# A change to a kernel

A Trainium2 kernel in raw Bass. Each change is traced through the code before it is run; then its result is given, and at the end why.

## The reference

~~~python
import numpy as np
import jax
import jax.numpy as jnp
def _softmax(x, axis=-1):
    return jax.nn.softmax(x, axis=axis)
def _gelu(x):
    return jax.nn.gelu(x, approximate=True)
def _silu(x):
    return jax.nn.silu(x)
def _sigmoid(x):
    return jax.nn.sigmoid(x)
def _layernorm(x, axis=-1, eps=1e-05):
    m = jnp.mean(x, axis=axis, keepdims=True)
    v = jnp.var(x, axis=axis, keepdims=True)
    return (x - m) / jnp.sqrt(v + eps)
def _scatter_add(tgt, idx, src, axis=0):
    return tgt.at[idx].add(src)
def _segment_sum(src, seg, n):
    return jax.ops.segment_sum(src, seg, n)
kernel_name = 'mk_adj_preln_d1_adj_r2_48ab88'
def setup_inputs(seed: int=0):
    np.random.seed(seed)
    _w = jnp.asarray
    def _rec_inputs():
        import jax
        import jax.numpy as jnp
        _gk = jax.random.key(seed)
        x = -0.0005207 + 1.001 * jax.random.normal(jax.random.fold_in(_gk, 1), (8192, 128), jnp.float32)
        _w = (1.0 + jnp.arange(8192, dtype=jnp.float32)) ** (-0.5)
        _w = _w / _w.mean()
        _pij = jnp.clip(0.00195312 * _w[:, None] * _w[None, :], 0.0, 1.0)
        _a = jax.random.uniform(jax.random.fold_in(_gk, 2), (8192, 8192)) < _pij
        adj = _a.astype(jnp.int32)
        return (x, adj)
    x, adj = _rec_inputs()
    def _L0_gnn_setup():
        import jax, jax.numpy as jnp
        import numpy as np
        ALPHA = 0.2
        NEG_INF = -9000000000000000.0
        key = jax.random.key(seed)
        k1, k2, k3, k4 = jax.random.split(key, 4)
        N, F_in, F_out = (4096, 128, 128)
        x = jax.random.normal(k1, (N, F_in), dtype=jnp.float32)
        adj = jax.random.randint(k2, (N, N), 0, 2, dtype=jnp.int32)
        W = jax.random.normal(k3, (F_in, F_out), dtype=jnp.float32) * (1.0 / np.sqrt(F_in))
        a = jax.random.normal(k4, (2 * F_out, 1), dtype=jnp.float32) * 0.05
        return {'x': x, 'adj': adj, 'W': W, 'a': a}
    _L0_gnn_all = _L0_gnn_setup()
    _L0_gnn_in = {k: v for k, v in _L0_gnn_all.items() if k in ('W', 'a')}
    del _L0_gnn_all
    return {'x': x, 'adj': adj, 'L0_gnn_W': _L0_gnn_in['W'], 'L0_gnn_a': _L0_gnn_in['a']}
def reference(x, adj, L0_gnn_W, L0_gnn_a):
    import jax
    import jax.numpy as jnp
    def _L0_gnn_ref(x, adj, W, a):
        import jax, jax.numpy as jnp
        import numpy as np
        ALPHA = 0.2
        NEG_INF = -9000000000000000.0
        h = x @ W
        F_out = h.shape[1]
        a1 = a[:F_out, 0]
        a2 = a[F_out:, 0]
        s1 = h @ a1
        s2 = h @ a2
        e = jax.nn.leaky_relu(s1[:, None] + s2[None, :], negative_slope=ALPHA)
        scores = jnp.where(adj > 0, e, NEG_INF)
        attention = jax.nn.softmax(scores, axis=1)
        h_prime = attention @ h
        return jax.nn.elu(h_prime)
    h = jnp.maximum(_layernorm(x, axis=-1), 0.0)
    x = x + _L0_gnn_ref(h, adj, L0_gnn_W, L0_gnn_a)
    return x
_drawn_inputs = setup_inputs
def setup_inputs(seed=0):
    import zlib
    import numpy as np
    out = dict(_drawn_inputs(seed))
    spreads = {}
    factors = {}
    for name, (base, spread) in spreads.items():
        noise = np.random.default_rng([zlib.crc32(name.encode()), seed]).standard_normal(out[name].shape)
        drawn = base * np.exp(spread * noise) if base else spread * noise
        out[name] = jnp.asarray(drawn.astype(out[name].dtype))
    for name, factor in factors.items():
        out[name] = (out[name] * factor).astype(out[name].dtype)
    return out
~~~

## The kernel

This version passes the check below. Parts that the changes do not touch are left out, as marked.

~~~python
import concourse.bass as bass
from concourse import mybir
from contextlib import ExitStack
dt = mybir.dt
ALU = mybir.AluOpType
ACT = mybir.ActivationFunctionType
AX = mybir.AxisListType
RMAX = bass.bass_isa.ReduceOp.max
ALPHA = 0.2
EPS = 1e-5
PLUS, MINUS = 0x20, 0x10
NOEDGE = PLUS | MINUS
PLUS4, MINUS4 = PLUS * 0x01010101, MINUS * 0x01010101
MINUS_RESCALE = 4.0
FP16_TOP = 32768.0
def build(nc, x, adj, W, a, out):
    N, F = x.shape
    P = 128
    NB = N // P
    NQ = 4
    QC = N // NQ
    NH = 2
    CC = QC // NH
    NS = 4
    NT = CC // 128
    NK = 4
    NJ = NH * NT * NK
    NI = NB // 2
    CH = 2 * NH
# ... lines 30 to 37 stand in the diff
    with ctx:
        def sb(name, shape, d):
            return ctx.enter_context(nc.sbuf_tensor(name, shape, d))
        def bank(name):
            return ctx.enter_context(nc.psum_tensor(name, [P, 512], f32))
        def sem(name):
            return ctx.enter_context(nc.semaphore(name))
        raw = sb("raw", [P, CH * NS * CC], dt.int32)
        noedge = sb("noedge", [P, NH, NS * CC], dt.uint8)
        code = sb("code", [P, NH, NS * CC], dt.int8)
        minus = sb("minus", [P, NH, NS * CW], u32)
        plus = sb("plus", [P, NH, NS * CW], u32)
        uv = sb("uv", [P, NJ, 4 * R], f16)
        s2row = sb("s2row", [P, QC], f32)
# ... lines 52 to 56 left out
        mean_h = sb("mean_h", [P, F], f32)
        scaled_plus = sb("scaled_plus", [P, 2, 2 * R], f32)
        both = sb("both", [P, 2, 2 * R], f32)
        sums = sb("sums", [P, 2, R], f32)
        empty = sb("empty", [P, 2], f32)
        den = sb("den", [P, 2], f32)
# ... lines 63 to 107 stand in the diff
        ones_ready = sem("ones_ready")
        weights_step = sem("weights_step")
        pe_weights = sem("pe_weights")
        bound_root = sem("bound_root")
        stats_step = sem("stats_step")
        var_ready = sem("var_ready")
# ... lines 114 to 122 stand in the diff
        s2_copied = sem("s2_copied")
        s2_step = sem("s2_step")
        s2max_ready = sem("s2max_ready")
        bexp_ready = sem("bexp_ready")
# ... lines 127 to 134 stand in the diff
        noedge_dve = sem("noedge_dve")
        noedge_act = sem("noedge_act")
# ... lines 137 to 139 left out
        masks_ready = sem("masks_ready")
        chunk_summed = sem("chunk_summed")
# ... lines 142 to 149 left out
        result_stored = sem("result_stored")
        FINISH_STEPS = 10
# ... lines 152 to 175 stand in the diff
                for q in range(CH):
                    sp.wait_ge(noedge_dve, CH * n + q - CH + 1)
                    sp.wait_ge(noedge_act, CH * n + q - CH + 1)
                    load_adj(sp, n, q, (0, 1))
            load_iteration(1)
            with sp.Fori(2, NI) as n:
                load_iteration(n)
                sp.wait_ge(result_ready, n - 1)
                sp.dma_start(out_tiles[:, bass.ds(2 * n - 4, 2), :], result[:, :, :])\
                    .then_inc(result_stored, 16)
                sp.dma_start(xres[:, :, :], x_tiles[:, bass.ds(2 * n - 2, 2), :]).then_inc(xres_landed, 16)
            sp.wait_ge(result_ready, NI - 1)
            sp.dma_start(out_tiles[:, NB - 4:NB - 2, :], result[:, :, :]).then_inc(result_stored, 16)
            sp.dma_start(xres[:, :, :], x_tiles[:, NB - 2:NB, :]).then_inc(xres_landed, 16)
            sp.wait_ge(result_ready, NI)
            sp.dma_start(out_tiles[:, NB - 2:NB, :], result[:, :, :]).then_inc(result_stored, 16)
            sp.wait_ge(result_stored, 16 * NI)
        @block.gpsimd
        def _(pool):
            pool.memset(ident[:, :], 0.0).then_inc(ident_ready, 1)
            pool.wait_ge(ident_ready, 1)
            pool.affine_select(out=ident[:, :], in_=ident[:, :], compare_op=ALU.not_equal, fill=1.0,
                               base=0, pattern=[[-1, P]], channel_multiplier=1).then_inc(ident_ready, 1)
            pool.wait_ge(ident_ready, 2)
# ... lines 200 to 232 stand in the diff
                    load_adj(act, *load, (2, 3))
# ... lines 234 to 251 stand in the diff
            def fetch_factors(pair):
                act.activation(a_now[:, :], a_plus[:, bass.ds(2 * pair, 2)], ACT.Copy)\
                    .then_inc(pair_factors, 1)
# ... lines 255 to 314 stand in the diff
                chunk(n, 0, load=(n, 2))
                fetch_factors(n - 1)
                scale_plus(n - 1, 0)
                chunk(n, 1, load=(n, 3))
                chunk(n, 2, load=None if last else (n + 1, 0))
# ... lines 320 to 325 left out
            act.wait_ge(plus_scaled, NB - 2)
# ... lines 327 to 331 left out
        def _(dve):
            dve.memset(ones[:, :], 1.0).then_inc(ones_ready, 1)
# ... lines 334 to 349 stand in the diff
                step[0] += 1
# ... lines 351 to 360 stand in the diff
                dve.tensor_tensor(ln[:, 3, part], mean_e, mean_o, ALU.add)
                dve.tensor_tensor(ln[:, 4, part], mean_e, mean_o, ALU.subtract)
                after(dve.tensor_tensor(ln[:, 5, part], m2_e, m2_o, ALU.add))
                dve.tensor_scalar(ln[:, 0, part], ln[:, 3, part], 0.5, None, ALU.mult)
                dve.tensor_scalar(ln[:, 5, part], ln[:, 5, part], 1.0 / F, EPS, ALU.mult, ALU.add)
# ... lines 366 to 456 stand in the diff
                dve.scalar_tensor_tensor(both[:, par, :], acc_minus[par][:, 0:2 * R], a_minus[:, bass.ds(b, 1)],
                                         scaled_plus[:, par, :], ALU.mult, ALU.add).then_inc(both_added, 1)
                dve.wait_ge(both_added, b + 1)
                dve.tensor_tensor(sums[:, par, :], both[:, par, 0:R], both[:, par, R:2 * R],
                                  ALU.add).then_inc(sums_ready, 1)
            def finish(pair):
                base = FINISH_STEPS * pair
                dve.wait_ge(sums_ready, 2 * pair + 2)
                dve.tensor_scalar(empty[:, :], sums[:, :, F], 0.0, None, ALU.is_equal).then_inc(finish_step, 1)
                dve.scalar_tensor_tensor(den[:, :], sums[:, :, F], 0.0, sums[:, :, F],
                                         ALU.is_equal, ALU.add).then_inc(finish_step, 1)
# ... lines 468 to 470 left out
                dve.tensor_scalar(rscale[:, :], rden[:, :], h_bound[:, :], None, ALU.mult).then_inc(finish_step, 1)
                dve.wait_ge(finish_step, base + 4)
                for par in range(2):
                    dve.tensor_scalar(fallback[:, par, :], mean_h[:, :], empty[:, par:par + 1], None,
                                      ALU.mult).then_inc(finish_step, 1)
                dve.wait_ge(finish_step, base + 6)
                for par in range(2):
                    ins = dve.scalar_tensor_tensor(y[:, par, :], sums[:, par, 0:F], rscale[:, par:par + 1],
                                                   fallback[:, par, :], ALU.mult, ALU.add)
                ins.then_inc(finish_step, 1)
                dve.wait_ge(finish_step, base + 7)
                dve.tensor_scalar(ymin[:, :, :], y[:, :, :], 0.0, None, ALU.min).then_inc(finish_step, 1)
            def finish_elu(pair):
                base = FINISH_STEPS * pair
                dve.wait_ge(elu_exp, pair + 1)
                dve.tensor_scalar(yexp[:, :, :], yexp[:, :, :], -1.0, None, ALU.add).then_inc(finish_step, 1)
                dve.wait_ge(finish_step, base + 9)
                dve.scalar_tensor_tensor(elu1[:, :, :], y[:, :, :], 0.0, yexp[:, :, :],
                                         ALU.max, ALU.add).then_inc(finish_step, 1)
                dve.wait_ge(finish_step, base + 10)
                dve.wait_ge(xres_landed, 16 * pair + 16)
            def put_result(pair, first=False):
                if not first:
                    dve.wait_ge(result_stored, 16 * pair)
                dve.tensor_tensor(result[:, :, :], elu1[:, :, :], xres[:, :, :], ALU.add)\
                    .then_inc(result_ready, 1)
            def scaled_factors(groups):
                for gr in groups:
                    dve.wait_ge(h_mm, gr + 1)
                    if gr >= 2:
                        dve.wait_ge(low_ready, 2 * gr - 2)
                    h4 = work[gr % 4][:, :].rearrange("p (k f) -> p k f", k=NK)
                    for w in range(2):
# ... lines 504 to 523 stand in the diff
                finish_elu(n - 1)
                put_result(n - 1, first=first)
                add_minus(2 * n, 0)
            iteration(1, first=True)
# ... lines 528 to 533 left out
        @block.tensor
        def _(pe):
# ... lines 536 to 613 stand in the diff
                        pe.wait_ge(both_added, 2 * n + q // NH - 1)
                    chunk(n, q)
# ... lines 616 to 631 left out
~~~

## The check

Each version is built for the chip and then run in the instruction-level simulator with its race detector on. The run must end, and the outputs must be finite and agree with the reference within bounds. A version can fail by a data race, a semaphore race, a deadlock, NaN or inf, wrong values, a read of memory that it has not written, or a refusal by the build. The simulator fills memory that was never written with NaN and refuses most reads of bytes that still belong to an earlier tile. The race detector takes semaphore waits and drains, with what follows from them, as order. Queue order serves between TensorE's matmuls and transposes, except in the row-tile case below; on another engine it does not order a compute instruction's write after an earlier compute instruction's read, whatever the distance. It also counts as data races, when nothing orders them, two engines on one PSUM bank and 32-partition quadrant, reads included; two matmuls from different row tiles of one tiling mode into one bank and quadrant; and two Pool instructions in which different Q7 cores both read or both write the same 16 partitions, the cores being counted from each operand's start partition. A wait on an engine's compute instruction covers its earlier compute instructions. Most reads of SBUF or PSUM bytes last written under another tensor's name are refused, padding included.

## Change 1, to the kernel above

~~~diff
--- before.py
+++ after.py
@@ -30,8 +30,11 @@
     R = F + 1
     CW = CC // 4
     G = NJ // NK
+    XP = 4
+    GP = G // XP
     f32, f16, u32 = dt.float32, dt.float16, dt.uint32
     x_tiles = x.rearrange("(b p) f -> p b f", p=P)
+    x_quarters = x.rearrange("(g m p) f -> g p m f", g=NQ, p=P)
     out_tiles = out.rearrange("(b p) f -> p b f", p=P)
     adj_view = adj.rearrange("(b s a) (g h c) -> g h a b s c", s=NS, a=32, g=NQ, h=NH)
     ctx = ExitStack()
@@ -63,45 +66,55 @@
         rden = sb("rden", [P, 2], f32)
         rscale = sb("rscale", [P, 2], f32)
         ident = sb("ident", [P, P], f32)
-        sel = sb("sel", [P, NS, NQ, 32], f32)
         ones = sb("ones", [P, P], f32)
         w_sb = sb("w_sb", [P, F], f32)
         w_t = sb("w_t", [P, F], f32)
         w_sq = sb("w_sq", [P, F], f32)
         a_sb = sb("a_sb", [P, 2], f32)
-        wa = sb("wa", [P, 2], f32)
         wa2_rep = sb("wa2_rep", [P, 32], f32)
-        stats = sb("stats", [P, NB, 6], f32)
-        ln = sb("ln", [P, 8, NB], f32)
-        colsum = sb("colsum", [P, 16], f32)
+        colsum = sb("colsum", [P, G], f32)
         colmean = sb("colmean", [P, 1], f32)
         colmean_rep = sb("colmean_rep", [P, P], f32)
         s1col = sb("s1col", [P, NB], f32)
-        small = sb("small", [P, 8], f32)
+        small = sb("small", [P, 12], f32)
+        wa1_row = sb("wa1_row", [P, F], f32)
+        a1_rep = sb("a1_rep", [P, P], f32)
+        hn_t_high = sb("hn_t_high", [P, G // 2, NK * P], f32)
         bexp = sb("bexp", [P, 2, NJ], f32)
         bscaled = sb("bscaled", [P, 2, NJ], f32)
         zmax = sb("zmax", [P, 3, NB], f32)
-        hn = sb("hn", [P, 2, 4, F], f32)
-        hn_set = sb("hn_set", [P, 4, 4 * P], f32)
-        uv32 = sb("uv32", [P, 2, 2, 4, F], f32)
+        hn = sb("hn", [P, 4, NQ, F], f32)
         slot_words = NS * CC
         raw_slot = [raw[:, q * slot_words:(q + 1) * slot_words].rearrange("p (s c) -> p s c", s=NS)
                     for q in range(CH)]
-        x_sb = uv[:, :, :].rearrange("p j c -> p (j c)")[:, 0:2 * NB * F].bitcast(f32)\
-            .rearrange("p (b f) -> p b f", f=F)
-        hn_t = raw[:, 2 * slot_words:2 * slot_words + N].bitcast(f32)
+        uv_flat = uv[:, :, :].rearrange("p j c -> p (j c)")
+        x_sb = uv_flat[:, 0:2 * NB * F].bitcast(f32).rearrange("p (m g f) -> p m g f", g=NQ, f=F)
+        low_start = 3 * NJ // 4 * 4 * R
+        hn_t_low = uv_flat[:, low_start:low_start + N].bitcast(f32).rearrange("p (m n) -> p m n", n=NK * P)
+        hn_t = [hn_t_low[:, m, :] for m in range(G // 2)] + [hn_t_high[:, m, :] for m in range(G // 2)]
+        uv32 = hn[:, :, :, :].rearrange("p (i w) k f -> p i w k f", w=2)
+        fallback, y, ymin, yexp, elu1, xres, result = [
+            hn[:, i // 2, 2 * (i % 2):2 * (i % 2) + 2, :] for i in range(7)]
+        early = noedge[:, :, :].rearrange("p i c -> p (i c)").bitcast(f32)
+        s1_terms = early[:, 0:NQ * F].rearrange("p (g f) -> p g f", f=F)
+        sel = early[:, NQ * F:2 * NQ * F].rearrange("p (s g a) -> p s g a", s=NS, g=NQ)
+        ln = early[:, 2 * NQ * F:2 * NQ * F + 8 * NB].rearrange("p (i b) -> p i b", b=NB)
+        stats = early[:, 2 * NQ * F + 8 * NB:2 * NQ * F + 14 * NB].rearrange("p (b i) -> p b i", i=6)
+        s1_half = uv_flat[:, low_start - 2 * NQ * 64:low_start].bitcast(f32).rearrange("p (g f) -> p g f", f=64)
+        s1_folded = code[:, :, :].rearrange("p i c -> p (i c)").bitcast(f32)\
+            .rearrange("p (m g f) -> p m g f", m=G, g=NQ)
         s2_turned = plus[:, :, :].rearrange("p h c -> p (h c)").bitcast(f32)\
             .rearrange("p (j a) -> p j a", a=32)
-        fallback, y, ymin, yexp, elu1, xres, result = [
-            uv32[:, i // 4, i // 2 % 2, 2 * (i % 2):2 * (i % 2) + 2, :] for i in range(7)]
         noedge_words = [noedge[:, h, :].bitcast(u32) for h in range(NH)]
         code_words = [code[:, h, :].bitcast(u32) for h in range(NH)]
         acc_plus = [bank(f"acc_plus{i}") for i in range(2)]
         acc_minus = [bank(f"acc_minus{i}") for i in range(2)]
         work = [bank(f"work{i}") for i in range(4)]
-        s1_ps, s1b_ps, mean_ps = acc_plus[0], acc_plus[1], acc_minus[0]
-        misc_ps = work[2]
-        x_landed = [sem(f"x_landed{i}") for i in range(4)]
+        s2_ps = acc_plus
+        s1b_ps = acc_minus[0][:, 0:NS * NB]
+        mean_ps = acc_minus[0][:, NS * NB:NS * NB + F]
+        misc_ps = acc_minus[1]
+        x_landed = [sem(f"x_landed{i}") for i in range(XP)]
         w_landed = sem("w_landed")
         adj_landed = [sem(f"adj_landed{q}") for q in range(CH)]
         ident_ready = sem("ident_ready")
@@ -114,9 +127,10 @@
         root_ready = sem("root_ready")
         hn_ready = sem("hn_ready")
         turned = sem("turned")
-        relu_done = sem("relu_done")
-        s1_mm = sem("s1_mm")
-        s1_copied = sem("s1_copied")
+        evac_dve = sem("evac_dve")
+        evac_act = sem("evac_act")
+        s1_step = sem("s1_step")
+        s1_summed = sem("s1_summed")
         s1b_mm = sem("s1b_mm")
         s1bias_ready = sem("s1bias_ready")
         s2_mm = sem("s2_mm")
@@ -127,8 +141,11 @@
         aexp_ready = sem("aexp_ready")
         mean_step = sem("mean_step")
         mean_mm = sem("mean_mm")
+        rstd_ready = sem("rstd_ready")
+        s2_part = sem("s2_part")
+        bscaled_ready = sem("bscaled_ready")
+        den_ready = sem("den_ready")
         h_mm = sem("h_mm")
-        set_ready = sem("set_ready")
         uv32_ready = sem("uv32_ready")
         high_ready = sem("high_ready")
         low_ready = sem("low_ready")
@@ -152,24 +169,31 @@
         S_ACT = 1
         S_DVE = NS - S_ACT
         block = ctx.enter_context(nc.Block())
+        def parity(n, q):
+            return q % 2 if isinstance(n, int) and n == 0 else q // NH
+        def half(n, q):
+            return q // 2 if isinstance(n, int) and n == 0 else q % NH
         def load_adj(eng, n, q, quarters):
-            b = 2 * n + q // NH
             for g in quarters:
                 eng.dma_start(raw_slot[q][32 * g:32 * g + 32, :, :],
-                              adj_view[g, q % NH, :, b, :, :]).then_inc(adj_landed[q], 16)
+                              adj_view[g, half(n, q), :, 2 * n + parity(n, q), :, :]).then_inc(adj_landed[q], 16)
+        def load_x(eng, i, quarters):
+            for g in quarters:
+                eng.dma_start(x_sb[:, GP * i:GP * (i + 1), g, :], x_quarters[g, :, GP * i:GP * (i + 1), :])\
+                    .then_inc(x_landed[i], 16)
+        def by_set(group):
+            return group.rearrange("f (k g b) -> f k g b", k=NK, g=NQ)
+        def by_node(bank_):
+            return bank_[:, :].rearrange("f (g b k) -> f k g b", g=NQ, k=NK)
         @block.sync
         def _(sp):
             sp.dma_start(w_sb[:, :], W).then_inc(w_landed, 16)
             for i in range(2):
                 sp.dma_start(a_sb[:, i:i + 1], a[i * F:(i + 1) * F, :]).then_inc(w_landed, 16)
-            for i in range(4):
-                part = slice(i * NB // 4, (i + 1) * NB // 4)
-                sp.dma_start(x_sb[:, part, :], x_tiles[:, part, :]).then_inc(x_landed[i], 16)
-            load_adj(sp, 0, 0, (0, 1))
-            load_adj(sp, 0, 1, (0, 1))
-            sp.wait_ge(set_ready, G)
-            load_adj(sp, 0, 2, (0, 1))
-            load_adj(sp, 0, 3, (0, 1))
+            for i in range(XP):
+                load_x(sp, i, (0, 1))
+            for q in range(CH):
+                load_adj(sp, 0, q, (0, 1))
             sp.wait_ge(low_ready, 2 * G)
             sp.dma_start(xres[:, :, :], x_tiles[:, 0:2, :]).then_inc(xres_landed, 16)
             def load_iteration(n):
@@ -200,33 +224,32 @@
             for s in range(NS):
                 for g in range(NQ):
                     pool.tensor_copy(sel[:, s, g, :], ident[:, 32 * s:32 * s + 32]).then_inc(ident_ready, 1)
-            def low_parts(gr):
-                pool.wait_ge(high_ready, 2 * gr + 2)
+            pool.wait_ge(weights_step, 6)
+            for gr in range(G):
+                pool.wait_ge(hn_ready, gr + 1)
+                if gr:
+                    pool.wait_ge(s1_step, 3 * gr)
+                row = wa1_row[:, :].rearrange("p (o f) -> p o f", o=1).to_broadcast([P, NQ, F])
+                pool.tensor_tensor(s1_terms[:, :, :], hn[:, gr % 4, :, :], row, ALU.mult).then_inc(s1_step, 1)
+                pool.wait_ge(s1_step, 3 * gr + 1)
+                pool.tensor_tensor(s1_half[:, :, :], s1_terms[:, :, 0:64], s1_terms[:, :, 64:128], ALU.add)\
+                    .then_inc(s1_step, 1)
+                pool.wait_ge(s1_step, 3 * gr + 2)
+                pool.tensor_tensor(s1_folded[:, gr, :, :], s1_half[:, :, 0:32], s1_half[:, :, 32:64], ALU.add)\
+                    .then_inc(s1_step, 1)
+            pool.wait_ge(s2_step, 1)
+            pool.partition_all_reduce(small[:, 1:2], small[:, 0:1], P, RMAX).then_inc(s2max_ready, 1)
+            for gr in range(G):
                 for w in range(2):
+                    pool.wait_ge(high_ready, 2 * gr + w + 1)
                     lo = uv[:, NK * gr:NK * gr + NK, 2 * R * w + R:2 * R * w + R + F]
                     hi = uv[:, NK * gr:NK * gr + NK, 2 * R * w:2 * R * w + F]
                     pool.tensor_tensor(lo, uv32[:, gr % 2, w, :, :], hi, ALU.subtract).then_inc(low_ready, 1)
-            by_set = hn_t.rearrange("f (g m b k) -> f m k g b", g=NQ, b=32, k=NK)
-            pool.wait_ge(relu_done, 16)
-            for gr in range(G):
-                if gr >= 4:
-                    pool.wait_ge(h_mm, gr - 3)
-                for k in range(NK):
-                    ins = pool.tensor_copy(hn_set[:, gr % 4, P * k:P * (k + 1)].rearrange("f (g b) -> f g b", g=NQ),
-                                           by_set[:, gr, k, :, :])
-                ins.then_inc(set_ready, 1)
-                if gr == 3:
-                    pool.wait_ge(s2_step, 1)
-                    pool.partition_all_reduce(small[:, 1:2], small[:, 0:1], P, RMAX).then_inc(s2max_ready, 1)
-                if gr >= 4:
-                    low_parts(gr - 4)
-            for gr in range(G - 4, G):
-                low_parts(gr)
         @block.scalar
         def _(act):
             def chunk(n, q, load=None, first=False):
                 c = CH * n + q
-                h = q % NH
+                h, slot = half(n, q), q % 2
                 if load is not None:
                     act.wait_ge(noedge_dve, c - 1)
                     act.wait_ge(noedge_act, c - 1)
@@ -234,18 +257,19 @@
                 act.wait_ge(adj_landed[q], 64 * n + 64)
                 if not first:
                     act.wait_ge(code_turned, c - 1)
-                act.activation(noedge[:, h, S_DVE * CC:].bitcast(dt.int8),
+                act.activation(noedge[:, slot, S_DVE * CC:].bitcast(dt.int8),
                                raw_slot[q][:, S_DVE:, :].rearrange("p s c -> p (s c)"),
                                ACT.Sign, scale=2.0, bias=small[:, 7:8]).then_inc(noedge_act, 1)
                 for s in range(NS):
-                    ins = act.activation(code[:, h, s * CC:(s + 1) * CC], s2row[:, h * CC:(h + 1) * CC],
+                    ins = act.activation(code[:, slot, s * CC:(s + 1) * CC], s2row[:, h * CC:(h + 1) * CC],
                                          ACT.Sign, bias=s1bias_at(n, q, s))
                 ins.then_inc(signs_ready, 1)
             def s1bias_at(n, q, s):
-                b = 2 * n + q // NH
+                b = 2 * n + parity(n, q)
                 return s1bias[:, bass.ds(b, 1), s:s + 1].rearrange("p b s -> p (b s)")
             def scale_plus(pair, par):
-                act.wait_ge(chunk_summed, CH * pair + NH * par + NH)
+                first = isinstance(pair, int) and pair == 0
+                act.wait_ge(chunk_summed, CH * pair + (3 + par if first else NH * par + NH))
                 act.wait_ge(pair_factors, pair + 1)
                 act.activation(scaled_plus[:, par, :], acc_plus[par][:, 0:2 * R], ACT.Copy,
                                scale=a_now[:, par:par + 1]).then_inc(plus_scaled, 1)
@@ -255,60 +279,74 @@
             def elu_exponential(pair):
                 act.wait_ge(finish_step, FINISH_STEPS * pair + 8)
                 act.activation(yexp[:, :, :], ymin[:, :, :], ACT.Exp).then_inc(elu_exp, 1)
-            load_adj(act, 0, 0, (2, 3))
-            load_adj(act, 0, 1, (2, 3))
-            act.wait_ge(weights_step, 4)
+            for i in range(XP):
+                load_x(act, i, (2, 3))
+            for q in range(CH):
+                load_adj(act, 0, q, (2, 3))
+            act.wait_ge(weights_step, 5)
             act.activation(small[:, 3:4], small[:, 2:3], ACT.Sqrt, scale=float(F)).then_inc(bound_root, 1)
             def root(i):
-                part = slice(i * NB // 4, (i + 1) * NB // 4)
+                part = slice(i * NB // XP, (i + 1) * NB // XP)
                 act.wait_ge(var_ready, i + 1)
                 act.activation(ln[:, 2, part], ln[:, 1, part], ACT.Sqrt).then_inc(root_ready, 1)
-            def relu(i):
-                for gr in range(4 * i, 4 * i + 4):
-                    act.wait_ge(turned, gr + 1)
-                    act.activation(hn_t[:, 4 * P * gr:4 * P * (gr + 1)], work[gr % 2][:, :], ACT.Relu,
-                                   accum_out=colsum[:, gr:gr + 1]).then_inc(relu_done, 1)
+            def normalise(gr):
+                act.wait_ge(rstd_ready, gr // GP + 1)
+                if gr >= 4:
+                    act.wait_ge(turned, gr - 3)
+                    act.wait_ge(s1_step, 3 * gr - 11)
+                for g in range(NQ):
+                    b = NQ * gr + g
+                    ins = act.activation(hn[:, gr % 4, g, :], x_sb[:, gr, g, :], ACT.Relu,
+                                         scale=ln[:, 7, b:b + 1], bias=ln[:, 3, b:b + 1])
+                ins.then_inc(hn_ready, 1)
+            def evacuate(gr):
+                act.wait_ge(turned, gr + 1)
+                act.activation(by_set(hn_t[gr]), by_node(work[gr % 4]), ACT.Copy,
+                               accum_out=colsum[:, gr:gr + 1]).then_inc(evac_act, 1)
+            def s2_rows(i):
+                act.wait_ge(s2_mm, i + 1)
+                act.activation(s2row[:, 512 * i:512 * (i + 1)].rearrange("p (m b k) -> p m k b", k=NK, b=32),
+                               s2_ps[i % 2][:, :].rearrange("p (m k b) -> p m k b", k=NK, b=32),
+                               ACT.Copy).then_inc(s2_copied, 1)
             root(0)
-            root(1)
-            relu(0)
-            root(2)
-            relu(1)
-            root(3)
-            relu(2)
-            relu(3)
+            for gr in range(G):
+                normalise(gr)
+                if gr % GP == GP - 2 and gr // GP + 1 < XP:
+                    root(gr // GP + 1)
+                if gr >= 2 and gr % 2:
+                    evacuate(gr - 2)
+            evacuate(G - 1)
             for i in range(4):
-                act.wait_ge(s2_mm, i + 1)
-                act.activation(s2row[:, 512 * i:512 * (i + 1)], work[i % 2][:, :], ACT.Copy).then_inc(s2_copied, 1)
-            act.wait_ge(s2_step, 4)
+                s2_rows(i)
+            act.wait_ge(s2_step, 3)
             act.activation(bexp[:, 0, :], s2_turned[:, :, 0], ACT.Exp, bias=small[:, 4:5]).then_inc(bexp_ready, 1)
             act.activation(bexp[:, 1, :], s2_turned[:, :, 0], ACT.Exp, bias=small[:, 5:6],
                            scale=ALPHA).then_inc(bexp_ready, 1)
             act.wait_ge(s1bias_ready, 2)
-            chunk(0, 0, first=True)
             def high_parts(groups):
                 for gr in groups:
                     for w in range(2):
                         act.wait_ge(uv32_ready, 2 * gr + w + 1)
                         act.activation(uv[:, NK * gr:NK * gr + NK, 2 * R * w:2 * R * w + F],
                                        uv32[:, gr % 2, w, :, :], ACT.Copy).then_inc(high_ready, 1)
-            high_parts(range(0, G // 2))
+            high_parts(range(0, 2))
+            chunk(0, 0, first=True)
+            high_parts(range(2, 4))
             chunk(0, 1, first=True)
-            high_parts(range(G // 2, G))
-            act.wait_ge(set_ready, G)
-            load_adj(act, 0, 2, (2, 3))
-            load_adj(act, 0, 3, (2, 3))
-            act.wait_ge(s2_step, 7)
+            high_parts(range(4, 8))
+            act.wait_ge(s2_step, 6)
             act.activation(a_plus[:, :], zmax[:, 1, :], ACT.Exp).then_inc(aexp_ready, 1)
             act.activation(a_minus[:, :], zmax[:, 2, :], ACT.Exp).then_inc(aexp_ready, 1)
-            act.wait_ge(aexp_ready, 2)
             chunk(0, 2, load=(1, 0))
+            high_parts(range(8, 11))
             chunk(0, 3, load=(1, 1))
+            high_parts(range(11, G))
             chunk(1, 0, load=(1, 2))
+            chunk(1, 1, load=(1, 3))
             fetch_factors(0)
             scale_plus(0, 0)
-            chunk(1, 1, load=(1, 3))
+            scale_plus(0, 1)
             chunk(1, 2, load=(2, 0))
-            scale_plus(0, 1)
             chunk(1, 3, load=(2, 1))
             elu_exponential(0)
             def iteration(n, last=False):
@@ -334,16 +372,18 @@
             dve.memset(small[:, 7:8], -1.0).then_inc(s1bias_ready, 1)
             dve.wait_ge(w_landed, 48)
             dve.tensor_tensor(w_sq[:, :], w_sb[:, :], w_sb[:, :], ALU.mult).then_inc(weights_step, 1)
+            dve.wait_ge(ones_ready, 1)
+            dve.tensor_scalar(a1_rep[:, :], ones[:, :], a_sb[:, 0:1], None, ALU.mult).then_inc(weights_step, 1)
             dve.wait_ge(pe_weights, 1)
             dve.tensor_copy(w_t[:, :], misc_ps[:, 0:F]).then_inc(weights_step, 1)
-            dve.wait_ge(pe_weights, 3)
-            dve.tensor_copy(wa[:, :], misc_ps[:, 128:130]).then_inc(weights_step, 1)
+            dve.wait_ge(pe_weights, 4)
+            dve.tensor_scalar(wa2_rep[:, :], ones[:, 0:32], misc_ps[:, 128:129], None, ALU.mult)\
+                .then_inc(weights_step, 1)
             dve.reduce_max(small[:, 2:3], misc_ps[:, 256:256 + F], AX.X).then_inc(weights_step, 1)
-            dve.wait_ge(weights_step, 4)
-            dve.tensor_scalar(wa2_rep[:, :], ones[:, 0:32], wa[:, 1:2], None, ALU.mult).then_inc(weights_step, 1)
+            dve.tensor_copy(wa1_row[:, :], misc_ps[:, 384:384 + F]).then_inc(weights_step, 1)
             dve.wait_ge(bound_root, 1)
             dve.tensor_scalar(h_bound[:, :], small[:, 3:4], 1e-30, None, ALU.max).then_inc(weights_step, 1)
-            dve.wait_ge(weights_step, 6)
+            dve.wait_ge(weights_step, 7)
             dve.reciprocal(small[:, 6:7], h_bound[:, :]).then_inc(weights_step, 1)
             step = [0]
             def after(ins):
@@ -351,10 +391,10 @@
                 ins.then_inc(stats_step, 1)
                 dve.wait_ge(stats_step, step[0])
             def variances(i):
-                part = slice(i * NB // 4, (i + 1) * NB // 4)
-                dve.wait_ge(x_landed[i], 16)
-                for b in range(i * NB // 4, (i + 1) * NB // 4):
-                    ins = dve.bn_stats(stats[:, b, :], x_sb[:, b, :])
+                part = slice(i * NB // XP, (i + 1) * NB // XP)
+                dve.wait_ge(x_landed[i], 16 * NQ)
+                for b in range(i * NB // XP, (i + 1) * NB // XP):
+                    ins = dve.bn_stats(stats[:, b, :], x_sb[:, b // NQ, b % NQ, :])
                 after(ins)
                 mean_e, m2_e = stats[:, part, 1], stats[:, part, 2]
                 mean_o, m2_o = stats[:, part, 4], stats[:, part, 5]
@@ -366,91 +406,100 @@
                 after(dve.tensor_tensor(ln[:, 6, part], ln[:, 4, part], ln[:, 4, part], ALU.mult))
                 dve.scalar_tensor_tensor(ln[:, 1, part], ln[:, 6, part], 0.25, ln[:, 5, part],
                                          ALU.mult, ALU.add).then_inc(var_ready, 1)
-            def normalise(i):
-                part = slice(i * NB // 4, (i + 1) * NB // 4)
+            def inverse_roots(i):
+                part = slice(i * NB // XP, (i + 1) * NB // XP)
                 dve.wait_ge(root_ready, i + 1)
                 after(dve.reciprocal(ln[:, 3, part], ln[:, 2, part]))
                 after(dve.tensor_tensor(ln[:, 4, part], ln[:, 3, part], ln[:, 3, part], ALU.mult))
                 after(dve.tensor_tensor(ln[:, 5, part], ln[:, 4, part], ln[:, 1, part], ALU.mult))
                 after(dve.tensor_scalar(ln[:, 6, part], ln[:, 5, part], -0.5, 1.5, ALU.mult, ALU.add))
                 after(dve.tensor_tensor(ln[:, 7, part], ln[:, 6, part], ln[:, 3, part], ALU.mult))
-                for gr in range(4 * i, 4 * i + 4):
-                    if gr >= 2:
-                        dve.wait_ge(turned, gr - 1)
-                    for k in range(4):
-                        b = 4 * gr + k
-                        ins = dve.tensor_scalar(hn[:, gr % 2, k, :], x_sb[:, b, :], ln[:, 0, b:b + 1],
-                                                ln[:, 7, b:b + 1], ALU.subtract, ALU.mult)
-                    ins.then_inc(hn_ready, 1)
+                dve.scalar_tensor_tensor(ln[:, 3, part], ln[:, 0, part], -1.0, ln[:, 7, part],
+                                         ALU.mult, ALU.mult).then_inc(rstd_ready, 1)
+            def evacuate(groups):
+                for gr in groups:
+                    dve.wait_ge(turned, gr + 1)
+                    dve.tensor_scalar(by_set(hn_t[gr]), by_node(work[gr % 4]), 0.0, None, ALU.max, ALU.add,
+                                      accum_out=colsum[:, gr:gr + 1]).then_inc(evac_dve, 1)
             variances(0)
+            inverse_roots(0)
             variances(1)
-            normalise(0)
+            evacuate((0, 2))
+            inverse_roots(1)
             variances(2)
-            normalise(1)
+            evacuate((4, 6))
+            inverse_roots(2)
             variances(3)
-            normalise(2)
-            normalise(3)
-            dve.wait_ge(relu_done, 16)
-            dve.reduce_sum(colmean[:, :], colsum[:, :], AX.X).then_inc(mean_step, 1)
-            dve.wait_ge(mean_step, 1)
-            dve.tensor_scalar(colmean_rep[:, :], ones[:, :], colmean[:, :], 1.0 / N,
-                              ALU.mult, ALU.mult).then_inc(mean_step, 1)
-            dve.wait_ge(s1_mm, 1)
-            dve.tensor_copy(s1col[:, :], s1_ps[:, 0:NB]).then_inc(s1_copied, 1)
-            dve.wait_ge(s2_copied, 4)
-            dve.reduce_max(small[:, 0:1], s2row[:, :], AX.X).then_inc(s2_step, 1)
+            inverse_roots(3)
+            evacuate((8, 10, 12, 14))
+            for i in range(XP):
+                dve.wait_ge(s1_step, 3 * GP * (i + 1))
+                dve.reduce_sum(s1col[:, :].rearrange("p (g m) -> p m g", g=NQ)[:, GP * i:GP * (i + 1), :],
+                               s1_folded[:, GP * i:GP * (i + 1), :, :], AX.X).then_inc(s1_summed, 1)
+            for i in range(4):
+                dve.wait_ge(s2_copied, i + 1)
+                part = s2row[:, 512 * i:512 * (i + 1)]
+                dve.reduce_max(small[:, 8 + i:9 + i], part, AX.X).then_inc(s2_part, 1)
+                dve.transpose(s2_turned[:, 16 * i:16 * (i + 1), :].rearrange("p (t k) a -> p t k a", k=NK),
+                              part.rearrange("p (t b k) -> p t k b", b=32, k=NK)).then_inc(s2_part, 1)
+            dve.wait_ge(s2_part, 8)
+            dve.reduce_max(small[:, 0:1], small[:, 8:12], AX.X).then_inc(s2_step, 1)
             dve.wait_ge(s1b_mm, 1)
             dve.tensor_copy(s1bias[:, :, :].rearrange("p b s -> p s b"),
-                            s1b_ps[:, 0:NS * NB].rearrange("p (s b) -> p s b", s=NS)).then_inc(s1bias_ready, 1)
-            dve.transpose(s2_turned[:, :, :].rearrange("p (t k) a -> p t k a", k=NK),
-                          s2row[:, :].rearrange("p (t b k) -> p t k b", b=32, k=NK)).then_inc(s2_step, 1)
+                            s1b_ps.rearrange("p (s b) -> p s b", s=NS)).then_inc(s1bias_ready, 1)
             dve.wait_ge(s2max_ready, 1)
             dve.tensor_scalar(small[:, 4:5], small[:, 1:2], -1.0, None, ALU.mult).then_inc(s2_step, 1)
             dve.tensor_scalar(small[:, 5:6], small[:, 1:2], -ALPHA, None, ALU.mult).then_inc(s2_step, 1)
-            dve.wait_ge(s1_copied, 1)
             dve.tensor_scalar(zmax[:, 0, :], s1col[:, :], small[:, 1:2], None, ALU.add).then_inc(s2_step, 1)
-            dve.wait_ge(s2_step, 5)
-            dve.tensor_scalar(zmax[:, 1, :], zmax[:, 0, :], 1.0 - ALPHA, 0.0, ALU.mult, ALU.min)\
-                .then_inc(s2_step, 1)
-            dve.tensor_scalar(zmax[:, 2, :], zmax[:, 0, :], ALPHA - 1.0, 0.0, ALU.mult, ALU.min)\
-                .then_inc(s2_step, 1)
-            dve.wait_ge(mean_mm, 1)
-            dve.tensor_copy(mean_h[:, :], mean_ps[:, 0:F]).then_inc(mean_step, 1)
             dve.wait_ge(bexp_ready, 2)
-            dve.wait_ge(weights_step, 7)
+            dve.wait_ge(weights_step, 8)
             for w in range(2):
                 dve.tensor_scalar(bscaled[:, w, :], bexp[:, w, :], small[:, 6:7], FP16_TOP,
-                                  ALU.mult, ALU.mult).then_inc(bexp_ready, 1)
-                dve.tensor_scalar(uv[:, :, 2 * R * w + F], bexp[:, w, :], FP16_TOP, None,
-                                  ALU.mult).then_inc(bexp_ready, 1)
-            dve.wait_ge(bexp_ready, 6)
-            for w in range(2):
-                dve.scalar_tensor_tensor(uv[:, :, 2 * R * w + R + F], bexp[:, w, :], FP16_TOP,
-                                         uv[:, :, 2 * R * w + F], ALU.mult, ALU.subtract).then_inc(bexp_ready, 1)
+                                  ALU.mult, ALU.mult).then_inc(bscaled_ready, 1)
+            dve.wait_ge(bscaled_ready, 2)
+            def denominators(h):
+                sets = slice(NJ // NH * h, NJ // NH * (h + 1))
+                for w in range(2):
+                    dve.tensor_scalar(uv[:, sets, 2 * R * w + F], bexp[:, w, sets], FP16_TOP, None,
+                                      ALU.mult).then_inc(den_ready, 1)
+                dve.wait_ge(den_ready, 4 * h + 2)
+                for w in range(2):
+                    dve.scalar_tensor_tensor(uv[:, sets, 2 * R * w + R + F], bexp[:, w, sets], FP16_TOP,
+                                             uv[:, sets, 2 * R * w + F], ALU.mult, ALU.subtract)\
+                        .then_inc(den_ready, 1)
+            def constants():
+                dve.tensor_scalar(zmax[:, 1, :], zmax[:, 0, :], 1.0 - ALPHA, 0.0, ALU.mult, ALU.min)\
+                    .then_inc(s2_step, 1)
+                dve.tensor_scalar(zmax[:, 2, :], zmax[:, 0, :], ALPHA - 1.0, 0.0, ALU.mult, ALU.min)\
+                    .then_inc(s2_step, 1)
+                dve.reduce_sum(colmean[:, :], colsum[:, :], AX.X).then_inc(mean_step, 1)
+                dve.wait_ge(mean_step, 1)
+                dve.tensor_scalar(colmean_rep[:, :], ones[:, :], colmean[:, :], 1.0 / N,
+                                  ALU.mult, ALU.mult).then_inc(mean_step, 1)
             def chunk(n, q, first=False):
                 c = CH * n + q
-                h = q % NH
+                slot = q % 2
                 dve.wait_ge(adj_landed[q], 64 * n + 64)
                 if not first:
                     dve.wait_ge(code_ready, c - 1)
-                dve.tensor_scalar(noedge[:, h, 0:S_DVE * CC],
+                dve.tensor_scalar(noedge[:, slot, 0:S_DVE * CC],
                                   raw_slot[q][:, 0:S_DVE, :].rearrange("p s c -> p (s c)"),
                                   0.0, float(NOEDGE), ALU.is_le, ALU.mult).then_inc(noedge_dve, 1)
                 dve.wait_ge(noedge_dve, c + 1)
                 dve.wait_ge(noedge_act, c + 1)
                 dve.wait_ge(signs_ready, c + 1)
-                dve.scalar_tensor_tensor(code_words[h], code_words[h], MINUS4, noedge_words[h],
+                dve.scalar_tensor_tensor(code_words[slot], code_words[slot], MINUS4, noedge_words[slot],
                                          ALU.bitwise_xor, ALU.bitwise_or).then_inc(code_ready, 1)
                 dve.wait_ge(code_ready, c + 1)
                 if not first:
                     dve.wait_ge(chunk_summed, c - 1)
-                dve.transpose(minus[:, h, :].rearrange("p (t s a) -> p s t a", s=NS, a=32),
-                              code_words[h].rearrange("p (s t b) -> p s t b", s=NS, b=32))\
+                dve.transpose(minus[:, slot, :].rearrange("p (t s a) -> p s t a", s=NS, a=32),
+                              code_words[slot].rearrange("p (s t b) -> p s t b", s=NS, b=32))\
                     .then_inc(code_turned, 1)
                 dve.wait_ge(code_turned, c + 1)
-                dve.tensor_scalar(plus[:, h, :], minus[:, h, :], PLUS4, PLUS4,
+                dve.tensor_scalar(plus[:, slot, :], minus[:, slot, :], PLUS4, PLUS4,
                                   ALU.bitwise_and, ALU.bitwise_xor).then_inc(masks_ready, 1)
-                dve.tensor_scalar(minus[:, h, :], minus[:, h, :], MINUS4, MINUS4,
+                dve.tensor_scalar(minus[:, slot, :], minus[:, slot, :], MINUS4, MINUS4,
                                   ALU.bitwise_and, ALU.bitwise_xor).then_inc(masks_ready, 1)
             def add_minus(b, par):
                 dve.wait_ge(plus_scaled, b + 1)
@@ -504,20 +553,32 @@
                         factor = bscaled[:, w, NK * gr:NK * gr + NK].rearrange("p (k o) -> p k o", o=1)\
                             .to_broadcast([P, NK, F])
                         dve.tensor_tensor(uv32[:, gr % 2, w, :, :], h4, factor, ALU.mult).then_inc(uv32_ready, 1)
+            scaled_factors(range(0, 2))
+            denominators(0)
+            constants()
             chunk(0, 0, first=True)
-            scaled_factors(range(0, G // 2))
+            scaled_factors(range(2, 4))
+            dve.wait_ge(mean_mm, 1)
+            dve.tensor_copy(mean_h[:, :], mean_ps).then_inc(mean_step, 1)
             chunk(0, 1, first=True)
-            scaled_factors(range(G // 2, G))
+            scaled_factors(range(4, 8))
+            dve.wait_ge(h_mm, G // 2)
+            denominators(1)
+            scaled_factors(range(8, 10))
+            chunk(0, 2)
+            scaled_factors(range(10, 12))
+            chunk(0, 3)
+            scaled_factors(range(12, G))
             dve.wait_ge(aexp_ready, 2)
             dve.tensor_scalar(a_minus[:, :], a_minus[:, :], MINUS_RESCALE, None, ALU.mult).then_inc(aexp_ready, 1)
-            chunk(0, 2)
-            chunk(0, 3)
             dve.wait_ge(aexp_ready, 3)
             add_minus(0, 0)
+            add_minus(1, 1)
             def iteration(n, first=False):
                 chunk(n, 0)
                 chunk(n, 1)
-                add_minus(2 * n - 1, 1)
+                if not first:
+                    add_minus(2 * n - 1, 1)
                 finish(n - 1)
                 chunk(n, 2)
                 chunk(n, 3)
@@ -536,78 +597,89 @@
             pe.wait_ge(w_landed, 48)
             pe.wait_ge(ident_ready, 2)
             pe.transpose(misc_ps[:, 0:F], w_sb[:, :], ident[:, :]).then_inc(pe_weights, 1)
-            pe.wait_ge(ones_ready, 1)
-            pe.wait_ge(weights_step, 2)
+            pe.wait_ge(weights_step, 3)
             pe.matmul(misc_ps[:, 256:256 + F], ones[:, :], w_sq[:, :], start=True, stop=True)\
                 .then_inc(pe_weights, 1)
-            pe.matmul(misc_ps[:, 128:130], w_t[:, :], a_sb[:, :], start=True, stop=True).then_inc(pe_weights, 1)
-            def s1_columns(gr):
-                pe.wait_ge(relu_done, gr + 1)
-                for b in range(4 * gr, 4 * gr + 4):
-                    ins = pe.matmul(s1_ps[:, b:b + 1], hn_t[:, P * b:P * (b + 1)], wa[:, 0:1],
-                                    start=True, stop=True)
-                return ins
-            for gr in range(16):
-                pe.wait_ge(hn_ready, gr + 1)
-                if gr >= 2:
-                    pe.wait_ge(relu_done, gr - 1)
-                for k in range(4):
-                    ins = pe.transpose(work[gr % 2][:, P * k:P * (k + 1)], hn[:, gr % 2, k, :], ident[:, :])
-                ins.then_inc(turned, 1)
-                if gr == 0:
-                    pe.wait_ge(weights_step, 5)
-                else:
-                    s1_columns(gr - 1)
-            s1_columns(15).then_inc(s1_mm, 1)
-            for i in range(4):
+            pe.matmul(misc_ps[:, 128:129], w_t[:, :], a_sb[:, 1:2], start=True, stop=True).then_inc(pe_weights, 1)
+            pe.matmul(misc_ps[:, 384:384 + F], a1_rep[:, :], w_t[:, :], start=True, stop=True)\
+                .then_inc(pe_weights, 1)
+            def evacuated(upto):
+                if upto >= 1:
+                    pe.wait_ge(evac_dve, (upto + 1) // 2)
+                if upto >= 2:
+                    pe.wait_ge(evac_act, upto // 2)
+            def s2_along(i):
+                evacuated(4 * i + 4)
                 if i >= 2:
                     pe.wait_ge(s2_copied, i - 1)
+                part = hn_t_low if i < 2 else hn_t_high[:, :, :]
+                view = part.rearrange("f m (k g b) -> f g (m k) b", k=NK, g=NQ)
+                first = 4 * NK * (i % 2)
                 for g in range(NQ):
-                    ins = pe.matmul(work[i % 2][32 * g:32 * g + 32, :], wa2_rep[:, :],
-                                    hn_t[:, QC * g + 512 * i:QC * g + 512 * (i + 1)], start=True, stop=True)
+                    ins = pe.matmul(s2_ps[i % 2][32 * g:32 * g + 32, :], wa2_rep[:, :],
+                                    view[:, g, first:first + 4 * NK, :], start=True, stop=True)
                 ins.then_inc(s2_mm, 1)
-            pe.wait_ge(s1_copied, 1)
+            def h_group(gr):
+                if gr >= 4:
+                    pe.wait_ge(uv32_ready, 2 * gr - 6)
+                for k in range(NK):
+                    ins = pe.matmul(work[gr % 4][:, P * k:P * (k + 1)], hn_t[gr][:, P * k:P * (k + 1)],
+                                    w_sb[:, :], start=True, stop=True)
+                ins.then_inc(h_mm, 1)
+            for gr in range(G):
+                pe.wait_ge(hn_ready, gr + 1)
+                evacuated(gr - 3)
+                for k in range(NQ):
+                    ins = pe.transpose(work[gr % 4][:, P * k:P * (k + 1)], hn[:, gr % 4, k, :], ident[:, :])
+                ins.then_inc(turned, 1)
+                if gr == 2:
+                    pe.wait_ge(weights_step, 4)
+                if gr % GP == 2 and gr >= GP:
+                    s2_along(gr // GP - 1)
+            s2_along(3)
+            pe.wait_ge(s1_summed, XP)
             pe.wait_ge(ident_ready, 2 + NS * NQ)
             for s in range(NS):
                 ins = pe.matmul(s1b_ps[:, NB * s:NB * (s + 1)], sel[:, s, :, :].rearrange("p g b -> p (g b)"),
                                 s1col[:, :], start=True, stop=True)
             ins.then_inc(s1b_mm, 1)
+            for gr in range(4):
+                h_group(gr)
             pe.wait_ge(mean_step, 2)
-            pe.matmul(mean_ps[:, 0:F], colmean_rep[:, :], w_sb[:, :], start=True, stop=True).then_inc(mean_mm, 1)
-            pe.wait_ge(s2_copied, 4)
-            def h_group(gr):
-                pe.wait_ge(set_ready, gr + 1)
-                if gr >= 4:
-                    pe.wait_ge(uv32_ready, 2 * gr - 6)
+            pe.matmul(mean_ps, colmean_rep[:, :], w_sb[:, :], start=True, stop=True).then_inc(mean_mm, 1)
+            plus8 = [plus[:, i, :].bitcast(dt.float8e4).rearrange("p (t i k) -> p t k i", t=NT, k=NK)
+                     for i in range(2)]
+            minus8 = [minus[:, i, :].bitcast(dt.float8e4).rearrange("p (t i k) -> p t k i", t=NT, k=NK)
+                      for i in range(2)]
+            def products(par, slot, gr):
                 for k in range(NK):
-                    ins = pe.matmul(work[gr % 4][:, P * k:P * (k + 1)], hn_set[:, gr % 4, P * k:P * (k + 1)],
-                                    w_sb[:, :], start=True, stop=True)
-                ins.then_inc(h_mm, 1)
-            for gr in range(G):
-                h_group(gr)
-            plus8 = [plus[:, h, :].bitcast(dt.float8e4).rearrange("p (t i k) -> p t k i", t=NT, k=NK)
-                     for h in range(NH)]
-            minus8 = [minus[:, h, :].bitcast(dt.float8e4).rearrange("p (t i k) -> p t k i", t=NT, k=NK)
-                      for h in range(NH)]
-            def chunk(n, q, first=False):
-                h, par = q % NH, q // NH
+                    j = NK * gr + k
+                    ends = dict(start=(j == 0), stop=(j == NJ - 1))
+                    pe.matmul(acc_plus[par][:, 0:2 * R], plus8[slot][:, gr % NT, k, :], uv[:, j, 0:2 * R], **ends)
+                    ins = pe.matmul(acc_minus[par][:, 0:2 * R], minus8[slot][:, gr % NT, k, :],
+                                    uv[:, j, 2 * R:4 * R], **ends)
+                return ins
+            def chunk(n, q):
                 pe.wait_ge(masks_ready, 2 * CH * n + 2 * q + 2)
                 pe.ldweights(uv[:, 0, 0:P], tile_position=(0, 0))
                 for t in range(NT):
-                    if first:
-                        pe.wait_ge(low_ready, 2 * (NT * h + t) + 2)
-                    for k in range(NK):
-                        j = (NT * h + t) * NK + k
-                        ends = dict(start=(j == 0), stop=(j == NJ - 1))
-                        pe.matmul(acc_plus[par][:, 0:2 * R], plus8[h][:, t, k, :], uv[:, j, 0:2 * R], **ends)
-                        ins = pe.matmul(acc_minus[par][:, 0:2 * R], minus8[h][:, t, k, :],
-                                        uv[:, j, 2 * R:4 * R], **ends)
+                    ins = products(q // NH, q % 2, NT * (q % NH) + t)
                 ins.then_inc(chunk_summed, 1)
-            pe.wait_ge(bexp_ready, 8)
+            pe.wait_ge(s2_copied, 4)
             pe.wait_ge(s1bias_ready, 2)
             pe.wait_ge(mean_step, 3)
-            for q in range(CH):
-                chunk(0, q, first=q < NH)
+            for gr in range(G):
+                pe.wait_ge(low_ready, 2 * gr + 2)
+                if gr % NT == 0:
+                    pe.wait_ge(den_ready, 4 * (gr // NT) + 4)
+                for par in range(2):
+                    if gr % NT == 0:
+                        pe.wait_ge(masks_ready, 4 * (gr // NT) + 2 * par + 2)
+                    ins = products(par, par, gr)
+                    if gr % NT == NT - 1:
+                        ins.then_inc(chunk_summed, 1)
+                if gr + 4 < G:
+                    h_group(gr + 4)
             with pe.Fori(1, NI) as n:
                 for q in range(CH):
                     if q % NH == 0:
~~~

### Trace

1. Hunks in order.
 - Constants: `XP = 4`, `GP = 4`, `x_quarters`.
 - Buffers: `sel`, `ln`, `stats`, `s1_terms` become views of `noedge`; `s1_half`, `x_sb`, `hn_t_low` views of `uv`; `s1_folded` a view of `code`; `uv32` and the seven epilogue tiles views of `hn`; new `hn_t_high`, `wa1_row`, `a1_rep`.
 - Banks: `s2_ps` is `acc_plus`; `s1b_ps` and `mean_ps` share `acc_minus[0]`; `misc_ps` is `acc_minus[1]`.
 - Semaphores: new `evac_dve`, `evac_act`, `s1_step`, `s1_summed`, `rstd_ready`, `s2_part`, `bscaled_ready`, `den_ready`; `relu_done`, `s1_mm`, `s1_copied`, `set_ready` removed.
 - SP and ACT: x is loaded in quarters, all four first adjacency chunks are loaded at once.
 - Pool: s1 products and folds, then the max, then low parts.
 - ACT: `normalise`, odd evacuations, `s2_rows`, reordered chunks.
 - DVE: weights, `inverse_roots`, even evacuations, s2 parts, denominators.
 - PE: transposes interleaved with `s2_along`, then `h_group` and a first iteration that runs both parities per group.

2. Sizes. N=8192, F=128, NB=64, NJ=64, G=16, R=129. `uv` has 33024 f16 per partition. `x_sb` takes 0..16384; `low_start` is 48*516=24768; `hn_t_low` ends at 32960; `s1_half` takes 24256..24768. `early` has 2048 f32: 512 + 512 + 512 + 384 = 1920. `s1_folded` needs 16*4*32 = 2048 f32, exactly the 8192 bytes of `code`. All views fit. On space, `hn_t_high` adds 16 KiB and `hn` 4 KiB, while `hn_set` and `uv32` give back 16 KiB and `sel`, `ln`, `stats` about 5.5 KiB, so growth is about nil.

3. Weights. The increments of `weights_step` are w_sq 1, a1_rep 2, w_t 3, wa2_rep 4, reduce_max 5, wa1_row 6, h_bound 7, reciprocal 8. PE waits 3 before it reads w_sq, w_t and a1_rep; ACT waits 5; Pool waits 6; PE waits 4 before wa2_rep. Does a PE write meet the DVE read of the `misc_ps` bank? `dve.tensor_copy(w_t...)` is covered by `pe.wait_ge(weights_step, 3)`, and the later DVE reads follow `pe_weights` 4. Closed. The columns 384:512 of `misc_ps` stay in the bank.

4. Layer norm. `rstd_ready` is incremented by the instruction that writes `ln[:, 3, part]`, after a wait covering `ln[:, 7]`. ACT then forms Relu(x*rstd - mean*rstd). Is `ln[:, 3]` overwritten while still read on the DVE? Its last reader, the product into `ln[:, 7]`, goes through `after`, which waits. Closed.

5. Reuse of `hn`. For gr=4, ACT waits `turned` 1 and `s1_step` 1, the transposes and the Pool product of group 0. For gr=15 it waits `turned` 12 and `s1_step` 34 = 3*11+1. Closed. Pool rewrites `s1_terms` only after `s1_step` 3*gr, and `s1_half` after 3*gr+1. No race there.

6. The transpose pipeline, by hand. PE at gr needs `hn_ready` gr+1 and `evacuated(gr - 3)`. DVE runs variances 0, inverse_roots 0, variances 1, evacuates 0 and 2, inverse_roots 1, variances 2, evacuates 4 and 6, inverse_roots 2, variances 3, inverse_roots 3, then 8 to 14. ACT normalises 0, 1, 2, takes `root(1)`, normalises 3, evacuates 1, and so on. `normalise(4)` needs `rstd_ready` 2, behind evacuations 0 and 2; these need `turned` 3, which `hn_ready` 3 allows. `normalise(8)` needs evacuations 4 and 6, so `turned` 7; PE at gr=6 needs two even and one odd evacuation, all available. Up to here nothing blocks.

7. The interleaved `s2_along`. The condition is `gr % GP == 2 and gr >= GP`: gr=6 calls `s2_along(0)`, gr=10 calls `s2_along(1)`, gr=14 calls `s2_along(2)`. At gr=6 `evacuated(4)` needs `evac_dve` 2 and `evac_act` 2; ACT evacuates group 3 during its gr=5 pass. At gr=10 `evacuated(8)` needs four of each; ACT evacuates 7 at its gr=9 pass. Both go through, since for i<2 there is no `s2_copied` wait.

8. At gr=14 with i=2, `evacuated(12)` needs `evac_dve` 6 (groups 0..10) and `evac_act` 6 (groups 1..11). DVE has passed `inverse_roots(3)`, because ACT runs `root(3)` after `normalise(10)`; ACT evacuates 11 in its gr=13 pass. These waits are met. Then `if i >= 2: pe.wait_ge(s2_copied, i - 1)` waits for `s2_copied` >= 1. Who raises it?

9. Only `s2_rows` carries `.then_inc(s2_copied, 1)`, and ACT calls it in `for i in range(4): s2_rows(i)`, placed after the whole `for gr in range(G)` loop and after `evacuate(G - 1)`. The printed ACT code from `root(0)` to that loop is continuous, so no earlier call can be hidden in it. `evacuate(15)` begins with `act.wait_ge(turned, 16)`.

10. `turned` reaches 16 only with the transposes of gr=15. PE issues those in the trip after `s2_along(2)`; at gr=14 `turned` is 15. ACT does get through its loop: `normalise(15)` needs `turned` 12 and `s1_step` 34, and `evacuate(13)` needs `turned` 14. It then stops at `turned` >= 16. PE stops at `s2_copied` >= 1. Each engine's stream is in order, so neither passes its wait: PE waits for ACT's `s2_rows(0)`, and ACT waits for PE's last transposes. The cycle does not depend on timing. Could `turned` be raised elsewhere? Its increments in the shown code are the sixteen `ins.then_inc(turned, 1)`, one per trip.

11. Remaining places, briefly. `denominators(1)` writes sets 32..63 over `hn_t_low` after `dve.wait_ge(h_mm, G // 2)`, when groups 0..7 have been multiplied. `mean_ps` is read before PE's `mean_step` 3 wait, so `acc_minus[0]` is free for the products. `sel` in `noedge` is read by PE before `s1b_mm`, and both writers of that slot follow it. The low-half rhs view merges m stride 512 with k stride 128 over 4, giving 16*32 = 512 columns, one bank. `tensor_scalar` with `None`, `ALU.max, ALU.add` and `accum_out` rests on the builder's reading of the second operation; the Trainium skill names an accumulator output for it but not that call form.

12. Weighing. No certain data race or missing write appears before the transpose loop ends. The refusal risk of the accumulating form is small and unsettled. The circular wait between `pe.wait_ge(s2_copied, 1)` at gr=14 and `act.wait_ge(turned, 16)` is certain on every schedule, so the forecast is that the run hangs with PE and ACT blocked on each other.

Verdict before the run: it deadlocks (chance of passing: 3 in 100).

### Result

The version deadlocked.

~~~text
DeadlockException: Deadlock detected!
simulate(): machine quiescent with 54 timeline(s) still parked — deadlock:
  core 0 I-1131: parked on SemWait { wait: SyncWait { sync_type: semaphore, id: 126, ant_name: Some("s2_copied"), wait_mode: sem_ge_imm, wait_value: Some(1), wait_reg: None }, receive_overhead_ns: 7 }
  core 0 I-1666: parked on SemWait { wait: SyncWait { sync_type: semaphore, id: 126, ant_name: Some("s2_copied"), wait_mode: sem_ge_imm, wait_value: Some(1), wait_reg: None }, receive_overhead_ns: 29 }
[cut]
~~~

## Trying a fix

Steps 8 to 10 found this cycle. Both printed lines wait for `s2_copied` (id 126) at 1: `s2_along(2)` on PE and, by its order, likely the DVE's first s2 part. The list is cut. `s2_rows(0)` must precede ACT's wait for `turned` 16; moving it keeps PE's interleave.

~~~diff
--- before.py
+++ after.py
@@ -316,6 +316,8 @@
                 if gr >= 2 and gr % 2:
                     evacuate(gr - 2)
+                if gr == G - 2:
+                    s2_rows(0)
             evacuate(G - 1)
-            for i in range(4):
+            for i in range(1, 4):
                 s2_rows(i)
             act.wait_ge(s2_step, 3)
~~~

At gr=14 ACT needs only `s2_mm` 1, raised by PE at gr=6, so `s2_copied` 1 no longer depends on `turned` 16. PE then finishes its transposes; `s2_along(3)` gets `s2_copied` 2 after `evacuate(15)`. The four increments keep their order and no memory is added. The first iteration's `h_mm`, `low_ready` and `chunk_summed` waits recount without a cycle. A race or wrong value hidden behind the hang, for instance in `accum_out`, is the remaining risk. Chance of passing: 79 in 100.

The patched version passed the check.

The run confirms that the cycle is gone and that no second fault shows; the patched version was not run on a chip. The patch cures the fault and keeps `s2_along(0)` to `s2_along(2)` inside PE's loop; `s2_along(3)` stood after it already. It gives up a little freedom on ACT, where `s2_rows(0)` now stands before `normalise(15)` and `evacuate(13)`. Calling `s2_along(2)` after PE's loop would break the cycle too (not run), but that call would then no longer stand between the transposes.

## Why change 1 failed

Two in-order streams deadlock when each stands at a wait whose increment lies behind the other's wait; this follows from the code, on every schedule. The same PE wait stood in the kernel before the change, but all the s2 matmuls followed the sixteen transposes, so ACT could finish its relu pass first. A chip would hang too (not run): the Trainium skill's page on hangs names an unsatisfiable set of semaphore waits as a cause.

The trace in hindsight. Steps 8 to 10 decided it, and their numbers hold on a recount: `evac_dve` 6, `evac_act` 6, `turned` 15, `s1_step` 34. The doubt left open in steps 11 and 12, the `tensor_scalar` form with `accum_out`, is settled as far as the check goes: the patched version leaves that line alone, was built, and passed.

To carry over. When a writer into a recycled pair of buffers is moved into an earlier loop on one engine, check that the engine which frees a buffer does so before its own wait for anything that the first engine issues after the write that needs that buffer, such as a later trip of the loop.
